# A change to a kernel

A Trainium2 kernel in raw Bass. Each change is traced through the code before it is run; then its result is given, and at the end why.

## The inputs

From the reference program:

~~~python
kernel_name = 'mk_cond_resid_d2_seqx_r4_0ec575'
~~~

The reference program's inputs, by name, type and shape:

~~~text
x: float32 [64, 64, 1024]
itok_B_8_3872: int32 [64]
itok_B_0_7: int32 [64]
L0_cond_log_dt: float32 [64]
L0_cond_C: float32 [64, 64, 2]
L0_cond_log_A_real: float32 [64, 64]
L0_cond_A_imag: float32 [64, 64]
L0_cond_D: float32 [64]
L1_cond_W: float32 [1024, 1024]
L1_cond_Wr: float32 [8, 1024]
L1_cond_A: float32 [8, 16, 1024]
L1_cond_B: float32 [8, 1024, 16]
~~~

## The kernel

This version passes the check below. Parts that the changes do not touch are left out, as marked.

~~~python
import math
from contextlib import ExitStack
from functools import partial
import concourse.bass as bass
from concourse import mybir
F32 = mybir.dt.float32
F32R = mybir.dt.float32r
I32 = mybir.dt.int32
U32 = mybir.dt.uint32
ALU = mybir.AluOpType
ACT = mybir.ActivationFunctionType
P = 128
SEQS, HEADS, LEN = 64, 64, 1024
MODES = 64
CH = LEN // P
# ... lines 16 to 26 left out
POWERS = SPAN + 1
CARRIED = CH - 1
EVENS, ODDS = slice(0, CARRIED, 2), slice(1, CARRIED - 1, 2)
KPITCH = 2 * P
DUO = 4
DUOS = HEADS // DUO
SQUARE, HALF = 32, LEN // 2
MAGIC = 1.5 * 2.0 ** 23
LN2_HI, LN2_LO = 0.693359375, -2.12194440054690583e-4
TWO_PI = 6.283185
def cond_resid_kernel(nc, x, lengths, languages, log_dt, C, log_A_real, A_imag, D, W, Wr, A, B, out):
# ... lines 38 to 40 left out
    with ExitStack() as ctx:
# ... lines 42 to 56 left out
        xt = [sb(f"xt{s}", [P, CH, P]) for s in range(2)]
        u_hi = [sb(f"u_hi{s}", [P, CH, P], F32R) for s in range(2)]
        u_lo = [sb(f"u_lo{s}", [P, CH, P], F32R) for s in range(2)]
# ... lines 60 to 65 left out
        state = sb("state", [P, 2, CARRIED, SEQS])
        swapped = sb("swapped", [P, 2, CARRIED - 1, SEQS])
        s_hi = sb("s_hi", [P, 2, CARRIED, SEQS], F32R)
        s_lo = sb("s_lo", [P, 2, CARRIED, SEQS], F32R)
# ... lines 70 to 77 left out
        warm = sb("warm", [P, 1])
        ratio = sb("ratio", [P, 1])
        half_sum = sb("half_sum", [P, 1])
        weight = sb("weight", [P, 2])
# ... lines 82 to 87 left out
        turn = sb("turn", [P, DUO, POWERS])
        angle = sb("angle", [P, DUO, POWERS])
# ... lines 90 to 100 left out
        toe_rows_back = [bass.AP(t[:, :, :].tensor, P - 1, [[2 * P, P], [P, 2], [-1, P]]) for t in toe]
        pick = sb("pick", [P, 2, 2])
        DT_RE, TURNS, CC_RE, CC_IM, A_RE, AA_RE, A_IM, AA_IM = range(8)
        tab = sb("tab", [P, 8, HEADS])
        gen_tab = sb("gen_tab", [P, 4, DUO])
        second_tab = sb("second_tab", [P, 2])
        scan_tab = sb("scan_tab", [P, 4, DUO])
        pos = sb("pos", [P, POWERS])
        phase = sb("phase", [P, 4])
# ... lines 110 to 124 left out
        dt_re, turns = par[:, 0, 0:MODES], par[:, 1, 0:MODES]
# ... lines 126 to 143 left out
        px = pb("px", [P, CH, P])
        pc = pb("pc", [P, 2, CH, SEQS])
        pmg = pb("pmg", [P, 4, 512])
        pm = pmg[:, 0:3, :]
# ... lines 148 to 158 left out
        W_, A_, WR_, B_ = range(4)
# ... lines 160 to 173 left out
        rows_in = [sem(f"rows_in{s}") for s in range(2)]
        toe_in = [sem(f"toe_in{s}") for s in range(2)]
        result_dma = [sem(f"result_dma{s}") for s in range(2)]
        px_full = sem("px_full")
        xt_ready, uhi_ready, ulo_ready = sem("xt_ready"), sem("uhi_ready"), sem("ulo_ready")
# ... lines 179 to 182 left out
        shi_ready, slo_ready = sem("shi_ready"), sem("slo_ready")
# ... lines 184 to 188 left out
        wt_full, whi_ready, wlo_ready = sem("wt_full"), sem("whi_ready"), sem("wlo_ready")
# ... lines 190 to 193 left out
        par_act, par_dve = sem("par_act"), sem("par_dve")
        prm_full, prm_ready = sem("prm_full"), sem("prm_ready")
        far_step, far_waved, far_magged, chunk_ready = sem("far_step"), sem("far_waved"), sem("far_magged"), sem("chunk_ready")
        gen_staged, scan_staged = sem("gen_staged"), sem("scan_staged")
        turn_ready, mag_ready = sem("turn_ready"), sem("mag_ready")
        angle_step, angle_ready = sem("angle_step"), sem("angle_ready")
        sin_ready, z_ready = sem("sin_ready"), sem("z_ready")
# ... lines 201 to 203 left out
        z_swapped, z2_ready = sem("z_swapped"), sem("z2_ready")
        k_ready, k_stored = sem("k_ready"), sem("k_stored")
        pad_stored = sem("pad_stored")
# ... lines 207 to 213 stand in the diff
        SCAN = 8
        SWAPS = 3
        DT_STEPS = 16
        A_STEPS = 24
        CC_STEPS = 48
        @block.sync
        def _(sp):
# ... lines 221 to 224 left out
            def load_rows(b, m):
                i, s = 2 * b + m, m % 2
                for h in range(2):
                    sp.dma_start(rows[s][h * SEQS:(h + 1) * SEQS, :],
                                 bass.AP(x.tensor, (2 * i + h) * LEN, [[HEADS * LEN, SEQS], [1, LEN]])
                                 ).then_inc(rows_in[s], 16)
            def load_blocks(b, m):
                i, s = 2 * b + m, m % 2
                for k in range(P // SQUARE):
                    for d in range(SEQS // SQUARE):
                        sp.dma_start(
                            rows[s][k * SQUARE:(k + 1) * SQUARE, d * HALF:(d + 1) * HALF].rearrange(
                                "p (n l) -> p n l", l=SQUARE),
                            bass.AP(x.tensor, 2 * i * LEN + k * SQUARE + d * (SQUARE * HEADS * LEN),
                                    [[HEADS * LEN, SQUARE], [P, 2 * CH], [1, SQUARE]])
                        ).then_inc(rows_in[s], 16)
# ... lines 241 to 295 left out
            sp.wait_ge(px_full, 1)
# ... lines 297 to 300 left out
            load_rows(0, 1)
# ... lines 302 to 304 left out
            with nc.allow_non_contiguous_dma(reason="four samples"):
                sp.dma_start(bass.AP(kpad_rows.tensor, P, [[KPITCH, DUO], [1, 1]]), k_first[0:DUO, :]
# ... lines 307 to 314 left out
            sp.wait_ge(px_full, 2)
            load_w(5)
            sp.wait_ge(wt_full, w_tile(0) + 1)
            load_w(4)
# ... lines 319 to 325 stand in the diff
            load_blocks(0, 4)
            sp.wait_ge(pm_free, 6)
# ... lines 328 to 338 left out
            def step(b, m, rows_left=True, first=False):
                if rows_left:
                    sp.wait_ge(xt_ready, 2 * b + m + 3)
                    load_blocks(b, m + 4)
                block_powers(b, m + 3, first)
# ... lines 344 to 350 stand in the diff
                for m in range(2):
                    step(b, m)
# ... lines 353 to 360 left out
                    sp.dma_start(bass.AP(out.tensor, (HEADS - 2 + h) * LEN + c0, [[HEADS * LEN, SEQS], [1, c1 - c0]]),
                                 result[1][h * SEQS:(h + 1) * SEQS, c0:c1]).then_inc(result_dma[1], 16)
# ... lines 363 to 368 stand in the diff
            vec.memset(ident[:, :], 0.0).then_inc(consts, 1)
            pool.wait_ge(consts, 1)
            vec.affine_select(out=ident[:, :], in_=ident[:, :], compare_op=ALU.not_equal, fill=1.0,
                              base=0, pattern=[[-1, P]], channel_multiplier=1).then_inc(ident_ready, 1)
            vec.iota(pos[:, :], [[-1, POWERS]], base=SPAN, channel_multiplier=0,
                     allow_small_or_imprecise_dtypes=True).then_inc(consts, 1)
            vec.iota(sample_no[:, :], [[P, CH]], base=0, channel_multiplier=1,
# ... lines 376 to 381 stand in the diff
            vec.tensor_copy(lang_f[:, :], lang_i[:, :]).then_inc(masks, 1)
            pool.wait_ge(masks, 2)
            for c in range(CH):
                ins = vec.tensor_scalar(valid[:, c, :], len_f[:, :], sample_no[:, c:c + 1], 0.0, ALU.subtract, ALU.max)
# ... lines 386 to 408 stand in the diff
                vec.tensor_copy(gen_tab[:, :, :], tab[:, DT_RE:CC_IM + 1, bass.ds(g * DUO, DUO)]
                                ).then_inc(gen_staged, 1)
            def stage_scan(g):
                vec.tensor_copy(scan_tab[:, :, :], tab[:, A_RE:AA_IM + 1, bass.ds(g * DUO, DUO)]
                                ).then_inc(scan_staged, 1)
            def stage_second(g):
                vec.tensor_copy(second_tab[:, :], tab[:, CC_IM, bass.ds(g * DUO + 2, 2)]).then_inc(second_staged, 1)
# ... lines 416 to 421 stand in the diff
                pool.wait_ge(scan, SCAN * (2 * b + 2))
                stage_scan(b + 1)
                pool.wait_ge(z2_turned, 2 * b + 1)
# ... lines 425 to 439 stand in the diff
                act.wait_ge(wt_full, k + 1)
                turned, hi = tile_views(k, w_hi, bt_hi)
                nc.scalar.activation(hi, turned, ACT.Copy).then_inc(whi_ready, 1)
            def copy_parameters(k, n):
                act.wait_ge(prm_full, n)
                nc.scalar.activation(tab[:, k:k + 2, :], par_psum(k).rearrange("p (k h) -> p k h", k=2), ACT.Copy
                                     ).then_inc(prm_ready, 1)
            def turns_of(g, staged, heads=range(DUO)):
                for h in heads:
                    ins = nc.scalar.activation(turn[:, h, :], pos[:, :], ACT.Identity, bias=phase[:, 0:1],
                                               scale=gen_scalar(TURNS, g, h, staged))
                if heads[-1] == DUO - 1:
                    ins.then_inc(turn_ready, 1)
            def magnitudes(g, staged, reused=False):
                if reused:
                    act.wait_ge(z_ready, g)
                for h in range(DUO):
                    ins = nc.scalar.activation(mag[:, h, :], pos[:, :], ACT.Exp,
                                               scale=gen_scalar(DT_RE, g, h, staged))
                ins.then_inc(mag_ready, 1)
            def waves(g):
                act.wait_ge(angle_ready, g + 1)
                nc.scalar.activation(angle[:, :, :], angle[:, :, :], ACT.Sin, scale=-TWO_PI).then_inc(sin_ready, 1)
            def swap_powers(g, heads=slice(0, DUO)):
                act.wait_ge(z_ready, g + 1)
                for out_half, in_half in (halves, halves[::-1]):
                    ins = nc.scalar.activation(z_swap[out_half, heads, :], Z[in_half, heads, 0:SPAN], ACT.Copy)
                return ins
# ... lines 468 to 479 left out
            def kernel_row(j):
                act.wait_ge(row_full, j + 1)
                nc.scalar.activation(k_row[j][:, :], row_psum[:, j, :], ACT.Copy).then_inc(k_ready, 1)
            def split_rows(b, m, first=False):
                i, s = 2 * b + m, m % 2
                act.wait_ge(px_full, i + 1)
                if not first:
                    act.wait_ge(ylo_ready, i - 1)
                nc.scalar.activation(xt[s][:, :, :], px[:, :, :], ACT.Copy).then_inc(xt_ready, 1)
                if not first:
                    act.wait_ge(conv_done, i - 1)
                nc.scalar.activation(u_hi[s][:, :, :], px[:, :, :], ACT.Copy).then_inc(uhi_ready, 1)
            def split_turned(b, m):
                i, s = 2 * b + m, m % 2
                act.wait_ge(xt_ready, i + 1)
                act.wait_ge(conv_done, i - 1)
                nc.scalar.activation(u_hi[s][:, :, :], xt[s][:, :, :], ACT.Copy).then_inc(uhi_ready, 1)
            def split_toe(b, m, back=toe_back, first=False):
                i, s = 2 * b + m, m % 2
                act.wait_ge(toe_in[s], 16 * (b + m // 2) + 16)
                if not first:
                    act.wait_ge(near_done, i)
                nc.scalar.activation(t_hi[:, :, :], back[s], ACT.Copy).then_inc(thi_ready, 1)
            def split_obs(b, m, first=False):
                i, s = 2 * b + m, m % 2
                act.wait_ge(z_ready, b + m // 2 + 1)
                if not first:
                    act.wait_ge(conv_done, i - 1)
                nc.scalar.activation(zo_hi[s][:, :, :], z_back[s], ACT.Copy, scale=sigma[:, 0:1]
                                     ).then_inc(zhi_ready, 1)
            def split_ctr(b, m):
                act.wait_ge(ct_full, 2 * b + m + 1)
                nc.scalar.activation(c_hi[:, :, :], ct_psum, ACT.Copy).then_inc(chi_ready, 1)
            def split_ct(b, m):
                act.wait_ge(ct_ready, 2 * b + (m - FIRST_BLOCKED + 1))
                nc.scalar.activation(c_hi[:, :, :], ct[:, :, :], ACT.Copy).then_inc(chi_ready, 1)
# ... lines 516 to 519 left out
            def copy_states(b, m, first=False):
                i = 2 * b + m
                act.wait_ge(v_full, i + 1)
                if not first:
                    act.wait_ge(slo_ready, i)
                nc.scalar.activation(state[:, :, EVENS, :], v_psum[:, :, EVENS, :], ACT.Copy).then_inc(evens_ready, 1)
                act.wait_ge(evens_ready, i + 1)
                swap_state(i, slice(0, CARRIED - 1, 2), state).then_inc(v_copied, 1)
            def swap_odd(b, m, n):
                i = 2 * b + m
                act.wait_ge(scan, SCAN * i + 2 * n + 2)
                swap_state(i, slice(2 * n + 1, 2 * n + 2), state).then_inc(swap_ready, 1)
            def split_states(b, m, first=False):
                i = 2 * b + m
                act.wait_ge(scan, SCAN * (i + 1))
                if not first:
                    act.wait_ge(conv_done, i)
                nc.scalar.activation(s_hi[:, :, :, :], state[:, :, :, :], ACT.Copy).then_inc(shi_ready, 1)
            def split_y(b, m):
                s = m % 2
                act.wait_ge(merged, 2 * b + m + 1)
                nc.scalar.activation(y_hi[s][:, :, :], xt[s][:, :, :], ACT.Copy).then_inc(yhi_ready, 1)
            def ratios(b, m):
                act.wait_ge(router, ROUTER * (2 * b + m) + 2)
                nc.scalar.activation(ratio[:, :], top[:, 0:1], ACT.Exp, scale=-1.0, bias=top[:, 1:2]
                                     ).then_inc(ratio_ready, 1)
            def split_gated(b, m):
                act.wait_ge(gt_full, 2 * b + m + 1)
                nc.scalar.activation(gt_hi[:, :], pg[:, 0:P], ACT.Copy).then_inc(gthi_ready, 1)
            def evacuate(b, m, j):
# ... lines 550 to 555 left out
                nc.scalar.activation(result[s][:, c0:c1], pm[:, n, 0:c1 - c0], ACT.Copy).then_inc(pm_free, 1)
# ... lines 557 to 561 left out
                                  result[s][h * SEQS:(h + 1) * SEQS, c0:c1]).then_inc(result_dma[s], 16)
            act.sem_inc(pm_free, 3)
            act.sem_inc(z2_turned, 1)
# ... lines 565 to 591 stand in the diff
            for q in range(2):
                nc.scalar.activation(far_wave[:, q, :, :], far_wave[:, q, :, :], ACT.Sin, scale=-TWO_PI,
                                     bias=phase[:, 2 + q:3 + q]).then_inc(far_waved, 1)
            copy_states(0, 0, first=True)
            weight(1)
            swap_odd(0, 0, 0)
            swap_powers(0, slice(2, 4))
            swap_odd(0, 0, 1)
# ... lines 600 to 617 stand in the diff
            weight(6)
            swap_odd(0, 1, 0)
            waves(1)
            weight(7)
            swap_odd(0, 1, 1)
            magnitudes(1, False, reused=True)
            swap_odd(0, 1, 2)
            weight(8)
            split_states(0, 1)
            weight(9)
            swap_powers(1)
            ratios(0, 0)
# ... lines 630 to 636 stand in the diff
            split_obs(0, 2)
            evacuate(0, 0, 0)
            evacuate(0, 0, 1)
            magnitudes(2, False, reused=True)
            split_obs(0, 3)
# ... lines 642 to 662 stand in the diff
                split_toe(b, m + 1)
                evacuate(b, m - 1, 2)
                if rows_left:
                    if m == 1:
                        split_obs(b, m + 2)
                    split_ct(b, m + 2)
                split_states(b, m + 1)
                if rows_left and m == 0:
                    split_obs(b, m + 2)
                if kernels and m == 1:
                    nc.scalar.activation(warm[:, :], phase[:, 0:1], ACT.Exp)
                ratios(b, m)
                if kernels and m == 0:
                    act.wait_ge(gen_staged, b)
                    turns_of(None, True)
                    magnitudes(None, True)
                if kernels and m == 1:
                    swap_powers(b + 2)
                    turn_powers(b + 2, True)
                if rows_left:
                    split_turned(b, m + 2)
# ... lines 684 to 710 left out
        def _(dve):
            n_par = [0]
            def par_step(ins, behind=0):
                n_par[0] += 1
                ins.then_inc(par_dve, 1)
                dve.wait_ge(par_dve, n_par[0] - behind)
# ... lines 717 to 719 left out
            vec.memset(phase[0:MODES, 0:1], 0.25)
            vec.memset(phase[MODES:P, 0:1], 0.0)
            vec.memset(phase[0:MODES, 1:2], 0.0)
            vec.memset(sigma[0:MODES, :], 1.0)
            vec.memset(sigma[MODES:P, :], -1.0)
            vec.memset(phase[MODES:P, 1:2], 0.25).then_inc(tables, 1)
            dve.wait_ge(tables, 1)
            for h in range(2):
                vec.memset(pick[0:MODES, h, h:h + 1], 1.0)
            vec.tensor_scalar(phase[:, 2:4], phase[:, 0:2], TWO_PI, None, ALU.mult).then_inc(tables, 1)
            def angles(g, more=1):
                dve.wait_ge(turn_ready, g + 1)
                vec.tensor_scalar(angle[:, :, :], turn[:, :, :], MAGIC, None, ALU.add).then_inc(angle_step, 1)
                dve.wait_ge(angle_step, g + 1 + more)
                vec.scalar_tensor_tensor(out=angle[:, :, :], in0=angle[:, :, :], scalar=MAGIC, in1=turn[:, :, :],
                                         op0=ALU.subtract, op1=ALU.subtract).then_inc(angle_ready, 1)
            def powers(g, first=False):
                dve.wait_ge(sin_ready, g + 1)
                dve.wait_ge(mag_ready, g + 1)
                if not first:
                    dve.wait_ge(zlo_ready, 2 * g)
                    dve.wait_ge(z_swapped, g)
                vec.tensor_tensor(Z[:, :, :], angle[:, :, :], mag[:, :, :], ALU.mult).then_inc(z_ready, 1)
            def exact_exp(out, x, n, behind):
                k, q, two_k = ex_k[:, 0:n], ex_q[:, 0:n], ex_2k[:, 0:n]
                yield par_step(vec.tensor_scalar(k, x, 1.0 / math.log(2.0), MAGIC, ALU.mult, ALU.add), behind)
                yield par_step(vec.tensor_scalar(k, k, MAGIC, -126.0, ALU.subtract, ALU.max), behind)
                yield par_step(vec.tensor_scalar(k, k, 127.0, None, ALU.min), behind)
                yield par_step(vec.scalar_tensor_tensor(out=out, in0=k, scalar=-LN2_HI, in1=x,
                                                        op0=ALU.mult, op1=ALU.add), behind)
                yield par_step(vec.scalar_tensor_tensor(out=out, in0=k, scalar=-LN2_LO, in1=out,
                                                        op0=ALU.mult, op1=ALU.add), behind)
# ... lines 752 to 784 left out
            dve.wait_ge(prm_ready, 1)
# ... lines 786 to 789 left out
            ins.then_inc(turn_ready, 1)
            angles(0, more=0)
            dve.wait_ge(par_act, 4)
# ... lines 793 to 809 left out
            powers(0, first=True)
            def far_turns():
                for f in range(2):
                    vec.tensor_scalar(far_turn[:, f, :], tab[:, TURNS, :], float(SPAN << f), None, ALU.mult
                                      ).then_inc(far_step, 1)
            def far_phases():
                dve.wait_ge(far_step, 2)
                for q in range(2):
                    vec.tensor_scalar(far_wave[:, q, :, :], far_turn[:, :, :], phase[:, q:q + 1], MAGIC, ALU.add, ALU.add
                                      ).then_inc(far_step, 1)
                dve.wait_ge(far_step, 4)
                vec.scalar_tensor_tensor(
                    out=far_wave[:, :, :, :].rearrange("p q f h -> p q (f h)"),
                    in0=far_wave[:, :, :, :].rearrange("p q f h -> p q (f h)"), scalar=MAGIC,
                    in1=far_turn[:, :, :].rearrange("p f h -> p (f h)").unsqueeze(1).to_broadcast([P, 2, 2 * HEADS]),
                    op0=ALU.subtract, op1=ALU.subtract).then_inc(far_step, 1)
            def low_weight(k):
                dve.wait_ge(whi_ready, k + 1)
# ... lines 828 to 844 stand in the diff
                    blocks = rows[s][:, d * HALF:(d + 1) * HALF].rearrange("p (h c l) -> p h c l", h=2, l=SQUARE)
                    ins = vec.transpose(turned, blocks)
                ins.then_inc(xt_ready, 1)
            def split_toe(b, m, back=toe_back):
                dve.wait_ge(thi_ready, 2 * b + m + 1)
                vec.tensor_tensor(t_lo[:, :, :], back[m % 2], t_hi[:, :, :].bitcast(F32), ALU.subtract
                                  ).then_inc(tlo_ready, 1)
            def split_obs(b, m):
                s = m % 2
                dve.wait_ge(zhi_ready, 2 * b + m + 1)
                vec.scalar_tensor_tensor(out=zo_lo[s][:, :, :], in0=z_back[s], scalar=sigma[:, 0:1],
                                         in1=zo_hi[s][:, :, :].bitcast(F32), op0=ALU.mult, op1=ALU.subtract
                                         ).then_inc(zlo_ready, 1)
            def split_ctr(b, m, kernel=True):
                i, s = 2 * b + m, m % 2
                dve.wait_ge(chi_ready, i + 1)
                if kernel:
                    vec.reduce_sum(k_col[s][:, :], ct_psum[:, :, 0:MODES], axis=mybir.AxisListType.X).then_inc(k_ready, 1)
                vec.tensor_tensor(c_lo[:, :, :], ct_psum, c_hi[:, :, :].bitcast(F32), ALU.subtract
                                  ).then_inc(clo_ready, 1)
# ... lines 865 to 889 left out
            def turn_first_powers():
                dve.wait_ge(prm_ready, 2)
                dve.wait_ge(z_ready, 1)
# ... lines 893 to 895 left out
            def rotate_first_powers(j):
                if j:
                    dve.wait_ge(z_swapped, 1)
                else:
                    dve.wait_ge(z_half, 2)
                for h in (2 * j, 2 * j + 1):
                    ins = vec.scalar_tensor_tensor(out=Z2[:, h, :], in0=z_swap[:, h, :],
                                                   scalar=gen_scalar(CC_IM, 0, h, False), in1=Z2[:, h, :],
                                                   op0=ALU.mult, op1=ALU.add)
                ins.then_inc((z2_half, z2_ready)[j], 1)
            def scan_states(b, m, staged=True):
                i = 2 * b + m
                start = SCAN * i
                def add(chunks, source, at, name, into=None):
# ... lines 910 to 935 left out
            def split_states(b, m):
                i = 2 * b + m
                dve.wait_ge(shi_ready, i + 1)
                vec.tensor_tensor(s_lo[:, :, :, :], state[:, :, :, :], s_hi[:, :, :, :].bitcast(F32), ALU.subtract
                                  ).then_inc(slo_ready, 1)
            def hold():
                vec.tensor_copy(held[:, :], lang_f[:, :])
            def merge(b, m, behind_conv=hold):
                i, s = 2 * b + m, m % 2
                dve.wait_ge(ulo_ready, i + 1)
                dve.wait_ge(conv_done, i + 1)
                behind_conv()
                for h in range(2):
                    ins = vec.copy_predicated(xt[s][:, :, h * SEQS:(h + 1) * SEQS], valid[:, :, :], pc[:, h, :, :])
                ins.then_inc(merged, 1)
            def split_y(b, m):
                i, s = 2 * b + m, m % 2
                dve.wait_ge(yhi_ready, i + 1)
                vec.tensor_tensor(y_lo[s][:, :, :], xt[s][:, :, :], y_hi[s][:, :, :].bitcast(F32), ALU.subtract
                                  ).then_inc(ylo_ready, 1)
            def route(b, m, behind_logits=hold, behind_top=hold):
# ... lines 957 to 960 left out
                vec.tensor_tensor(logits[:, :], gate[:, L0:L0 + EXPERTS], bias[:, :], ALU.add).then_inc(router, 1)
# ... lines 962 to 973 left out
                vec.reciprocal(weight[:, 0:1], half_sum[:, :]).then_inc(router, 1)
                dve.wait_ge(router, base + 6)
                vec.tensor_tensor(weight[:, 1:2], weight[:, 0:1], ratio[:, :], ALU.mult).then_inc(router, 1)
                vec.tensor_scalar(gate1[:, :], expert_no[:, :], top_no[:, 0:1], weight[:, 0:1],
                                  ALU.is_equal, ALU.mult)
                dve.wait_ge(router, base + 7)
                vec.tensor_scalar(gate2[:, :], expert_no[:, :], top_no[:, 1:2], weight[:, 1:2],
                                  ALU.is_equal, ALU.mult).then_inc(router, 1)
                dve.wait_ge(router, base + 8)
                vec.tensor_tensor(gates[:, :], gate1[:, :], gate2[:, :], ALU.add).then_inc(router, 1)
# ... lines 984 to 987 left out
            def split_gated(b, m):
                dve.wait_ge(gthi_ready, 2 * b + m + 1)
                vec.tensor_tensor(gt_lo[:, :], pg[:, 0:P], gt_hi[:, :].bitcast(F32), ALU.subtract
                                  ).then_inc(gtlo_ready, 1)
# ... lines 992 to 998 stand in the diff
            dve.wait_ge(tables, 2)
            vec.scalar_tensor_tensor(out=k_first[:, :], in0=k_first[:, :], scalar=1.0, in1=d_col[:, :],
                                     op0=ALU.add, op1=ALU.add).then_inc(tables, 1)
# ... lines 1002 to 1004 left out
            for half, q, row in ((halves[0], 0, A_RE), (halves[1], 1, A_RE), (halves[1], 0, A_IM)):
                vec.tensor_tensor(tab[half, row:row + 2, :], far_wave[half, q, :, :], far_mag[half, :, :], ALU.mult)
            vec.scalar_tensor_tensor(out=tab[halves[0], A_IM:A_IM + 2, :], in0=far_wave[halves[0], 1, :, :], scalar=-1.0,
                                     in1=far_mag[halves[0], :, :], op0=ALU.mult, op1=ALU.mult).then_inc(chunk_ready, 1)
            dve.wait_ge(chunk_ready, 1)
            scanning = scan_states(0, 0, staged=False)
            next(scanning)
# ... lines 1012 to 1024 stand in the diff
            merge(0, 0)
            split_y(0, 0)
            low_weight(4)
            low_weight(5)
            scanning = scan_states(0, 1, staged=False)
            next(scanning)
            split_toe(0, 1, toe_rows_back)
            split_obs(0, 1)
            low_weight(6)
            next(scanning)
            low_weight(7)
            next(scanning)
            powers(1)
            next(scanning)
            low_weight(8)
            low_weight(9)
            route(0, 0)
            low_weight(10)
# ... lines 1043 to 1053 stand in the diff
            split_obs(0, 3)
            split_ctr(0, 3)
            next(scanning)
# ... lines 1057 to 1073 stand in the diff
                if rows_left:
                    obs_split = partial(split_obs, b, m + 2)
                    early, late = (obs_split, toe_split) if m else (toe_split, obs_split)
# ... lines 1077 to 1079 left out
                    if kernels and m == 1:
                        powers(b + 2)
                    route(b, m, partial(kernel_column, m + 2), late)
                    turn_rows(b, m + 2)
                else:
                    route(b, m, behind_top=toe_split)
                split_states(b, m + 1)
                if rows_left:
                    split_rows(b, m + 2)
                if kernels and m == 0:
                    angles(b + 2)
                merge(b, m + 1, partial(split_gated, b, m))
# ... lines 1092 to 1096 left out
                if rows_left:
                    dve.wait_ge(scan_staged, b + m // 2 + 1)
                    scanning = scan_states(b, m + 2)
# ... lines 1100 to 1113 left out
        def _(pe):
            pe.wait_ge(ident_ready, 1)
            def turn_weight(k):
                what, place, n = TILE[k]
                loaded, staged = {W_: (w_in[n], w_rows[n]), A_: (a_in, a_rows), WR_: (wr_in, wr_rows),
# ... lines 1119 to 1121 left out
                if before:
                    pe.wait_ge(wlo_ready, before[-1] + 1)
# ... lines 1124 to 1144 left out
            def keep_busy(place, n):
                for _ in range(n):
                    nc.tensor.transpose(place, ident[:, :], ident[:, :])
            def kernel_row(j):
                if j:
                    pe.wait_ge(k_ready, j)
                for h in range(2):
                    ins = nc.tensor.matmul(row_psum[:, j, :], pick[:, h, :], Z2[:, 2 * j + h, :], start=h == 0,
                                           stop=h == 1, skip_group_check=True)
                ins.then_inc(row_full, 1)
# ... lines 1155 to 1159 left out
            def turn_rows(b, m, first=False):
                i, s = 2 * b + m, m % 2
                pe.wait_ge(rows_in[s], 32 * (b + m // 2 + 1))
                if not first:
                    pe.wait_ge(v_copied, i)
                    pe.wait_ge(scan, SCAN * (i - 1) + 1)
                for c in range(CH):
                    ins = nc.tensor.transpose(px[:, c, :], rows[s][:, c * P:(c + 1) * P], ident[:, :])
                ins.then_inc(px_full, 1)
# ... lines 1169 to 1174 left out
            def convolve(b, m, first=False):
                i, s = 2 * b + m, m % 2
                pe.wait_ge(uhi_ready, i + 1)
                pe.wait_ge(ulo_ready, i + 1)
# ... lines 1179 to 1189 left out
                pe.wait_ge(shi_ready, i + 1)
                pe.wait_ge(slo_ready, i + 1)
# ... lines 1192 to 1195 left out
            def control(b, m, alone=False):
# ... lines 1197 to 1200 left out
                pe.wait_ge(uhi_ready, i + 1)
                pe.wait_ge(ulo_ready, i + 1)
# ... lines 1203 to 1221 left out
            def project(b, m, j, c0=0, c1=CH):
# ... lines 1223 to 1234 left out
            def turn_gates(b, m, tables_split=None):
                pe.wait_ge(gated_ready, 2 * b + m + 1)
                if tables_split is not None:
# ... lines 1238 to 1248 left out
            pe.wait_ge(par_dve, A_STEPS)
            turn_parameters(0)
            turn_rows(0, 0, first=True)
            turn_weight(0)
            turn_weight(1)
# ... lines 1254 to 1260 stand in the diff
            pe.wait_ge(tables, 2)
            kernel_row(0)
            pe.wait_ge(xt_ready, 1)
            control(0, 0)
# ... lines 1265 to 1276 stand in the diff
            control(0, 1)
            wait_y(0, 0)
            pe.wait_ge(wlo_ready, 4)
            project(0, 0, 0, 0, 3)
            turn_weight(6)
            project(0, 0, 0, 3, 6)
            turn_weight(7)
            project(0, 0, 0, 6, 8)
# ... lines 1285 to 1287 left out
            pe.wait_ge(wlo_ready, w_tile(2) + 1)
            project(0, 0, 1, 0, 4)
            turn_weight(9)
            project(0, 0, 1, 4, 8)
            turn_weight(10)
            pe.wait_ge(wlo_ready, 10)
            convolve(0, 1)
            turn_gates(0, 0, 2)
            pe.wait_ge(wlo_ready, WTILES)
            turn_rows(0, 2)
            project(0, 0, 2, 0, 4)
# ... lines 1299 to 1301 left out
            project(0, 0, 2, 4, 7)
            add_loras(0, 0)
            project(0, 0, 2, 7, 8)
            add_lora(BANK_ORDER[2])
            control(0, 2)
# ... lines 1307 to 1320 stand in the diff
                project(b, m, 0)
                project(b, m, 1)
                turn_gates(b, m)
                convolve(b, m + 1)
                if rows_left:
                    control(b, m + 2, alone=True)
                project(b, m, 2, 0, 3)
                add_loras(b, m)
                project(b, m, 2, 3, 8)
# ... lines 1330 to 1337 left out
            project(LOOPS + 1, 1, 0)
            project(LOOPS + 1, 1, 1)
# ... lines 1340 to 1346 left out
def kernel(**inputs):
# ... lines 1348 to 1361 left out
~~~

## The check

Each version is built for the chip and then run in the instruction-level simulator with its race detector on. The run must end, and the outputs must be finite and agree with the reference within bounds. A version can fail by a data race, a semaphore race, a deadlock, NaN or inf, wrong values, a read of memory that it has not written, or a refusal by the build. The simulator fills memory that was never written with NaN and refuses most reads of bytes that still belong to an earlier tile. The race detector takes semaphore waits and drains, with what follows from them, as order. Queue order serves between TensorE's matmuls and transposes, except in the row-tile case below; on another engine it does not order a compute instruction's write after an earlier compute instruction's read, whatever the distance. It also counts as data races, when nothing orders them, two engines on one PSUM bank and 32-partition quadrant, reads included; two matmuls from different row tiles of one tiling mode into one bank and quadrant; and two Pool instructions in which different Q7 cores both read or both write the same 16 partitions, the cores being counted from each operand's start partition. A wait on an engine's compute instruction covers its earlier compute instructions. Most reads of SBUF or PSUM bytes last written under another tensor's name are refused, padding included.

## Change 1, to the kernel above

~~~diff
--- before.py
+++ after.py
@@ -207,7 +207,7 @@
         block = ctx.enter_context(nc.Block())
         LOOPS = PAIRS // 2 - 2
         START = 16
-        TURNED_BY_PE = 64
+        FIRST_LOADS = (64, 32 + 16 * 8)
         BLOCK_LOADS = 16 * 8
         FIRST_BLOCKED = 4
         ROUTER = 9
@@ -319,7 +319,7 @@
             sp.wait_ge(wt_full, w_tile(1) + 1)
             load_rows(0, 2)
             sp.wait_ge(wt_full, w_tile(5) + 1)
-            load_rows(0, 3)
+            load_blocks(0, 3)
             store_kernel(0, 2)
             load_toe(0, 2)
             sp.wait_ge(px_full, 3)
@@ -344,7 +344,7 @@
                 store_result(b, m)
                 store_kernel(b, m + 3)
                 load_toe(b, m + 3)
-            sp.wait_ge(px_full, 4)
+            sp.wait_ge(xt_ready, 4)
             load_blocks(0, 5)
             step(0, 1, rows_left=False, first=True)
             with sp.Fori(1, LOOPS) as b:
@@ -363,6 +363,15 @@
             store_last(0, range(2))
             store_last(1, range(2))
             store_last(2, range(1))
+        def scan_scalar(k, j, h, staged):
+            if staged:
+                n = 2 * (j % 2) + h
+                return scan_tab[:, k - A_RE, n:n + 1]
+            return tab[:, k, 2 * j + h:2 * j + h + 1]
+        def gen_scalar(k, g, h, staged):
+            if staged:
+                return gen_tab[:, k, h:h + 1]
+            return tab[:, k, DUO * g + h:DUO * g + h + 1]
         @block.gpsimd
         def _(pool):
             vec = nc.gpsimd
@@ -376,6 +385,10 @@
                      allow_small_or_imprecise_dtypes=True).then_inc(consts, 1)
             vec.iota(expert_no[:, :], [[1, EXPERTS]], base=0, channel_multiplier=0,
                      allow_small_or_imprecise_dtypes=True).then_inc(consts, 1)
+            pool.wait_ge(uhi_ready, 1)
+            pool.wait_ge(xt_ready, 1)
+            vec.tensor_tensor(u_lo[0][:, :, :], xt[0][:, :, :], u_hi[0][:, :, :].bitcast(F32), ALU.subtract
+                              ).then_inc(ulo_ready, 1)
             pool.wait_ge(small_in, 48)
             pool.wait_ge(consts, 4)
             vec.tensor_copy(len_f[:, :], len_i[:, :]).then_inc(masks, 1)
@@ -386,23 +399,42 @@
             ins.then_inc(masks, 1)
             vec.tensor_scalar(bias[:, :], expert_no[:, :], lang_f[:, :], LANG_BIAS, ALU.is_equal, ALU.mult
                               ).then_inc(masks, 1)
+            def turns_of(g):
+                pool.wait_ge(prm_ready, 1)
+                pool.wait_ge(angle_ready, g)
+                for h in range(DUO):
+                    ins = vec.tensor_scalar(turn[:, h, :], pos[:, :], gen_scalar(TURNS, g, h, False), phase[:, 0:1],
+                                            ALU.mult, ALU.add)
+                ins.then_inc(turn_ready, 1)
+            def angles(g):
+                pool.wait_ge(turn_ready, g + 1)
+                pool.wait_ge(z_ready, g)
+                vec.tensor_scalar(angle[:, :, :], turn[:, :, :], MAGIC, None, ALU.add).then_inc(angle_step, 1)
+                pool.wait_ge(angle_step, 2 * g)
+                vec.tensor_scalar(angle[:, :, :], angle[:, :, :], MAGIC, None, ALU.subtract).then_inc(angle_step, 1)
+                pool.wait_ge(angle_step, 2 * g + 1)
+                vec.tensor_tensor(angle[:, :, :], angle[:, :, :], turn[:, :, :], ALU.subtract).then_inc(angle_ready, 1)
+            def split_rows(b, m):
+                i, s = 2 * b + m, m % 2
+                pool.wait_ge(xt_ready, i + 1)
+                pool.wait_ge(uhi_ready, i + 1)
+                pool.wait_ge(ulo_ready, i)
+                vec.tensor_tensor(u_lo[s][:, :, :], xt[s][:, :, :], u_hi[s][:, :, :].bitcast(F32), ALU.subtract
+                                  ).then_inc(ulo_ready, 1)
+            def split_states(b, m):
+                pool.wait_ge(shi_ready, 2 * b + m + 1)
+                vec.tensor_tensor(s_lo[:, :, :, :], state[:, :, :, :], s_hi[:, :, :, :].bitcast(F32), ALU.subtract
+                                  ).then_inc(slo_ready, 1)
+            turns_of(1)
             pool.wait_ge(b_in, 32)
             for o in range(8):
                 vec.tensor_copy(b_sorted[:, o, :, :], b_rows[:, :, o, :]).then_inc(b_ready, 1)
-            pool.wait_ge(xt_ready, 2)
-            pool.wait_ge(uhi_ready, 2)
-            pool.wait_ge(ulo_ready, 1)
-            vec.tensor_tensor(u_lo[1][:, :, :], xt[1][:, :, :], u_hi[1][:, :, :].bitcast(F32), ALU.subtract
-                              ).then_inc(ulo_ready, 1)
-            pool.wait_ge(turn_ready, 2)
-            vec.tensor_scalar(angle[:, :, :], turn[:, :, :], MAGIC, None, ALU.add).then_inc(angle_step, 1)
-            pool.wait_ge(angle_step, 2)
-            vec.tensor_scalar(angle[:, :, :], angle[:, :, :], MAGIC, None, ALU.subtract).then_inc(angle_step, 1)
-            pool.wait_ge(angle_step, 3)
-            vec.tensor_tensor(angle[:, :, :], angle[:, :, :], turn[:, :, :], ALU.subtract).then_inc(angle_ready, 1)
-            pool.wait_ge(shi_ready, 2)
-            vec.tensor_tensor(s_lo[:, :, :, :], state[:, :, :, :], s_hi[:, :, :, :].bitcast(F32), ALU.subtract
-                              ).then_inc(slo_ready, 1)
+            angles(1)
+            split_rows(0, 1)
+            turns_of(2)
+            split_states(0, 1)
+            angles(2)
+            split_rows(0, 2)
             pool.wait_ge(prm_ready, 2)
             pool.wait_ge(chunk_ready, 1)
             def stage_gen(g):
@@ -416,6 +448,7 @@
             pool.wait_ge(scan, SCAN * 2)
             stage_scan(1)
             stage_second(2)
+            split_rows(0, 3)
             with pool.Fori(1, LOOPS) as b:
                 pool.wait_ge(z2_turned, 2 * b)
                 stage_gen(b + 2)
@@ -425,15 +458,6 @@
                 stage_second(b + 2)
             pool.wait_ge(scan, SCAN * (2 * LOOPS + 2))
             stage_scan(LOOPS + 1)
-        def scan_scalar(k, j, h, staged):
-            if staged:
-                n = 2 * (j % 2) + h
-                return scan_tab[:, k - A_RE, n:n + 1]
-            return tab[:, k, 2 * j + h:2 * j + h + 1]
-        def gen_scalar(k, g, h, staged):
-            if staged:
-                return gen_tab[:, k, h:h + 1]
-            return tab[:, k, DUO * g + h:DUO * g + h + 1]
         @block.scalar
         def _(act):
             def weight(k):
@@ -565,27 +589,27 @@
             act.sem_inc(z_stored, START)
             for s in range(2):
                 act.sem_inc(result_dma[s], START)
-            act.wait_ge(par_dve, A_STEPS)
+            act.wait_ge(par_dve, DT_STEPS)
             act.wait_ge(tables, 2)
-            nc.scalar.activation(sin1, turns, ACT.Sin, scale=TWO_PI).then_inc(par_act, 1)
-            nc.scalar.activation(sin_half, turns, ACT.Sin, scale=TWO_PI / 2).then_inc(par_act, 1)
-            copy_parameters(0, 1)
             nc.scalar.activation(expo, dt_re, ACT.Exp).then_inc(par_act, 1)
             nc.scalar.activation(tanh_half, dt_re, ACT.Tanh, scale=0.5).then_inc(par_act, 1)
+            copy_parameters(0, 1)
             act.wait_ge(consts, 3)
             act.wait_ge(prm_ready, 1)
             magnitudes(0, False)
             for f in range(2):
                 nc.scalar.activation(far_mag[:, f, :], tab[:, DT_RE, :], ACT.Exp, scale=float(SPAN << f)
                                      ).then_inc(far_magged, 1)
+            act.wait_ge(par_dve, A_STEPS)
+            nc.scalar.activation(sin1, turns, ACT.Sin, scale=TWO_PI).then_inc(par_act, 1)
+            nc.scalar.activation(sin_half, turns, ACT.Sin, scale=TWO_PI / 2).then_inc(par_act, 1)
+            act.wait_ge(px_full, 1)
+            nc.scalar.activation(u_hi[0][:, :, :], px[:, :, :], ACT.Copy).then_inc(uhi_ready, 1)
             waves(0)
+            nc.scalar.activation(xt[0][:, :, :], px[:, :, :], ACT.Copy).then_inc(xt_ready, 1)
             copy_parameters(CC_RE, 2)
             swap_powers(0, slice(0, 2)).then_inc(z_half, 1)
-            act.wait_ge(px_full, 1)
-            nc.scalar.activation(u_hi[0][:, :, :], px[:, :, :], ACT.Copy).then_inc(uhi_ready, 1)
             split_ctr(0, 0)
-            act.wait_ge(ulo_ready, 1)
-            nc.scalar.activation(xt[0][:, :, :], px[:, :, :], ACT.Copy).then_inc(xt_ready, 1)
             kernel_row(0)
             weight(0)
             act.wait_ge(far_step, 5)
@@ -600,18 +624,16 @@
             turn_second_powers()
             swap_odd(0, 0, 2)
             split_obs(0, 0, first=True)
-            split_ctr(0, 1)
-            kernel_row(1)
             split_toe(0, 0, toe_rows_back, first=True)
             split_states(0, 0, first=True)
             weight(2)
+            split_rows(0, 1, first=True)
+            split_ctr(0, 1)
+            kernel_row(1)
             weight(3)
-            split_rows(0, 1, first=True)
-            turns_of(1, False, range(0, 2))
+            weight(4)
             split_y(0, 0)
-            weight(4)
             weight(5)
-            turns_of(1, False, range(2, 4))
             copy_states(0, 1)
             split_toe(0, 1, toe_rows_back)
             split_obs(0, 1, first=True)
@@ -630,7 +652,6 @@
             weight(10)
             turn_powers(1, False)
             split_gated(0, 0)
-            turns_of(2, False)
             split_rows(0, 2)
             split_y(0, 1)
             split_ctr(0, 2)
@@ -642,21 +663,22 @@
             evacuate(0, 0, 2)
             copy_states(0, 2)
             split_ctr(0, 3)
-            for n in range(3):
-                swap_odd(0, 2, n)
+            swap_odd(0, 2, 0)
+            waves(2)
+            swap_odd(0, 2, 1)
+            split_turned(0, 3)
+            swap_odd(0, 2, 2)
+            nc.scalar.activation(warm[:, :], phase[:, 0:1], ACT.Exp)
+            ratios(0, 1)
             split_states(0, 2)
-            ratios(0, 1)
-            waves(2)
             split_toe(0, 2)
+            swap_powers(2)
             split_gated(0, 1)
-            split_rows(0, 3)
-            swap_powers(2)
             turn_powers(2, False)
+            split_y(0, 2)
+            copy_states(0, 3)
             evacuate(0, 1, 0)
             evacuate(0, 1, 1)
-            copy_states(0, 3)
-            split_y(0, 2)
-            nc.scalar.activation(warm[:, :], phase[:, 0:1], ACT.Exp)
             for n in range(3):
                 swap_odd(0, 3, n)
             def step(b, m, rows_left=True, kernels=True):
@@ -828,17 +850,15 @@
                 turned, hi = tile_views(k, w_hi, bt_hi)
                 vec.tensor_tensor(tile_views(k, w_lo, bt_lo)[1], turned, hi.bitcast(F32), ALU.subtract
                                   ).then_inc(wlo_ready, 1)
-            def split_rows(b, m, source=None):
-                i, s = 2 * b + m, m % 2
-                if source is None:
-                    dve.wait_ge(xt_ready, i + 1)
-                    source = xt[s]
+            def split_rows(b, m):
+                i, s = 2 * b + m, m % 2
+                dve.wait_ge(xt_ready, i + 1)
                 dve.wait_ge(uhi_ready, i + 1)
-                vec.tensor_tensor(u_lo[s][:, :, :], source[:, :, :], u_hi[s][:, :, :].bitcast(F32), ALU.subtract
+                vec.tensor_tensor(u_lo[s][:, :, :], xt[s][:, :, :], u_hi[s][:, :, :].bitcast(F32), ALU.subtract
                                   ).then_inc(ulo_ready, 1)
             def turn_rows(b, m):
                 i, s = 2 * b + m, m % 2
-                dve.wait_ge(rows_in[s], TURNED_BY_PE + BLOCK_LOADS * (b + m // 2 - 1))
+                dve.wait_ge(rows_in[s], FIRST_LOADS[s] + BLOCK_LOADS * (b + m // 2 - 1))
                 dve.wait_ge(ylo_ready, i - 1)
                 for d in range(SEQS // SQUARE):
                     turned = xt[s][:, :, :].rearrange("p c (h d b) -> p h c d b", h=2, b=SQUARE)[:, :, :, d, :]
@@ -992,7 +1012,6 @@
             turn_first_powers()
             rotate_first_powers(0)
             far_turns()
-            split_rows(0, 0, source=px)
             split_ctr(0, 0, kernel=False)
             far_phases()
             dve.wait_ge(d_in, 16)
@@ -1012,13 +1031,13 @@
             low_weight(1)
             next(scanning)
             next(scanning)
-            rotate_first_powers(1)
+            split_obs(0, 0)
             next(scanning)
-            split_obs(0, 0)
-            split_ctr(0, 1, kernel=False)
             split_toe(0, 0, toe_rows_back)
             split_states(0, 0)
+            rotate_first_powers(1)
             low_weight(2)
+            split_ctr(0, 1, kernel=False)
             low_weight(3)
             dve.wait_ge(masks, 4)
             dve.wait_ge(xt_ready, 1)
@@ -1043,11 +1062,10 @@
             rotate_powers(1, False)
             split_gated(0, 0)
             merge(0, 1)
-            angles(2)
-            split_rows(0, 2)
             split_y(0, 1)
             split_ctr(0, 2)
             split_obs(0, 2)
+            turn_rows(0, 3)
             dve.wait_ge(scan_staged, 1)
             scanning = scan_states(0, 2)
             next(scanning)
@@ -1057,17 +1075,13 @@
             next(scanning)
             next(scanning)
             route(0, 1)
+            powers(2)
+            split_toe(0, 2)
             split_states(0, 2)
-            split_toe(0, 2)
-            powers(2)
-            split_gated(0, 1)
-            split_rows(0, 3)
-            merge(0, 2)
             rotate_pair(2, 0, [gen_scalar(CC_IM, 2, h, False) for h in range(2)])
-            scanning = scan_states(0, 3)
-            next(scanning)
+            merge(0, 2, partial(split_gated, 0, 1))
             split_y(0, 2)
-            for _ in scanning:
+            for _ in scan_states(0, 3):
                 pass
             def step(b, m, rows_left=True, kernels=True, ahead=True):
                 toe_split = partial(split_toe, b, m + 1)
@@ -1254,7 +1268,7 @@
             pe.wait_ge(par_dve, CC_STEPS)
             pe.wait_ge(prm_ready, 1)
             turn_parameters(CC_RE)
-            keep_busy(pm[:, 2, 0:P], 10)
+            keep_busy(pm[:, 2, 0:P], 14)
             pe.wait_ge(z2_half, 1)
             pe.wait_ge(prm_ready, 2)
             turn_powers(0, 0, first=True)
@@ -1265,12 +1279,12 @@
             turn_weight(2)
             turn_rows(0, 1)
             keep_busy(pg[:, 0:P], 24)
+            pe.wait_ge(wlo_ready, 2)
+            convolve(0, 0, first=True)
             turn_powers(0, 1)
             kernel_row(1)
             pe.wait_ge(k_ready, 2)
             turn_weight(3)
-            pe.wait_ge(wlo_ready, 2)
-            convolve(0, 0, first=True)
             turn_weight(4)
             pe.wait_ge(merged, 1)
             turn_weight(5)
@@ -1307,14 +1321,14 @@
             turn_powers(0, 3)
             wait_y(0, 1)
             project(0, 1, 0)
-            turn_rows(0, 3)
             project(0, 1, 1)
             project(0, 1, 2, 0, 4)
             turn_gates(0, 1, 4)
             convolve(0, 2)
+            control(0, 3, alone=True)
+            project(0, 1, 2, 4, 6)
             add_loras(0, 1)
-            control(0, 3)
-            project(0, 1, 2, 4, 8)
+            project(0, 1, 2, 6, 8)
             add_lora(BANK_ORDER[2])
             def step(b, m, rows_left=True):
                 wait_y(b, m)
~~~

### Trace

1. Hunks in order.
- Constants: `FIRST_LOADS = (64, 160)` replaces `TURNED_BY_PE`.
- SP: tile 3 comes by `load_blocks(0, 3)`. The `px_full, 4` wait becomes `xt_ready, 4`.
- Scalar helpers move above the Pool block.
- Pool: gains the u_lo split of tile 0, `turns_of(1)`, `turns_of(2)`, `angles(2)`, and u_lo for tiles 2 and 3. It touches turn, angle, u_lo, `angle_step`, `angle_ready`, `turn_ready` and `ulo_ready`.
- ACT: parameter activations are reordered, xt[0] is written earlier, turns_of(1) and turns_of(2) are dropped, and `split_turned(0, 3)` replaces `split_rows(0, 3)`.
- DVE: `split_rows` loses `source`, and `turn_rows` uses `FIRST_LOADS[s]`. Calls for u_lo of tiles 0, 2 and 3 and for `angles(2)` go; `turn_rows(0, 3)` comes.
- PE: `keep_busy` 14, convolve(0,0) earlier, turn_rows(0,3) gone, `control(0, 3, alone=True)`.

2. Do the load counts fit? `load_rows` adds 2*16 = 32, and `load_blocks` adds 4*2*16 = 128. Slot 1 has tile 1 at 32, tile 3 at 160 and tile 5 at 288. DVE `turn_rows(0, 3)` waits for 160 + 128*(0+1-1) = 160, and tile 5 for 288. Slot 0 has 64 after tiles 0 and 2, and 192 for tile 4. PE waits for 32 for tile 1, and `load_blocks(0, 3)` is issued after `px_full, 2`, so its bytes cannot fill that count. `load_blocks(0, 5)` needs rows[1] read by the tile 3 transpose, and `sp.wait_ge(xt_ready, 4)` states that. The counts agree.

3. Can xt_ready be met by the wrong increment? ACT gives 1, 2 and 3; DVE gives 4 from `turn_rows(0, 3)`. On DVE that call follows `split_ctr(0, 2)`, which waits `chi_ready` 3. ACT raises that after `split_rows(0, 2)`, and such a wait covers ACT's earlier instructions. The old readers of xt[1] are covered: Pool's u_lo by `ulo_ready` 2 in `merge(0, 1)`, ACT's y_hi by `yhi_ready` 2, and DVE's own y_lo by the wait for `ylo_ready` i-1 = 2.

4. Is ulo_ready ordered where Pool hands over to DVE? Pool gives 1 to 4, each after `pool.wait_ge(ulo_ready, i)`. The fifth is DVE's `split_rows(1, 2)`, after `uhi_ready` 5. ACT gives that in `split_turned(1, 2)`, which in step (1,0) follows `act.wait_ge(gen_staged, b)` with b = 1. The first `gen_staged` comes inside Pool's loop, after `split_rows(0, 3)`. So the fourth precedes the fifth.

5. Early Pool and ACT work. Tile 0's u_lo reads xt[0] after `xt_ready` 1 and u_hi[0] after `uhi_ready` 1. `turns_of(1)` reads pos (consts 4 waited), tab (prm_ready 1) and phase; ACT waited `tables` 2 before the copy behind prm_ready 1. It overwrites turn after `angle_ready` 1, when DVE's angles(0) has read it. The pointer scalars are [P,1] SBUF operands, which Pool may read. The reordered activations feed `par_act`; the printed wait is for 4, all of them. Earlier uses in lines 752 to 784 are left out.

6. Does the start deadlock? Pool runs angles(1), split_rows(0,1), turns_of(2), split_states(0,1), angles(2), split_rows(0,2). ACT `waves(1)` needs angle_ready 2, raised before Pool waits on the states. DVE `powers(1)` needs sin_ready 2 and gives z_ready 2, which `angles(2)` awaits. The early `convolve(0, 0)` needs slo_ready 1: `split_states(0, 0)` on DVE now stands before `rotate_first_powers(1)`, and the ACT split of states stands before `split_ctr(0, 1)`. No cycle shows in printed lines.

7. angle_step counts, since the number of increments per angles call differs by engine. DVE's version has one increment:
`vec.tensor_scalar(angle..., MAGIC...).then_inc(angle_step, 1)`, then `dve.wait_ge(angle_step, g + 1 + more)`, then the `scalar_tensor_tensor` that reads angle as in0. Pool's version has two.
- Before the change: DVE angles(0) gives 1. Pool's gives 2 and 3. DVE angles(2) gives 4 and waits 2+1+1 = 4. DVE angles(3) gives 5 and waits 5. The waits were exact.
- After: DVE angles(0) gives 1 and waits 1. Pool angles(1) gives 2 and waits 2g = 2, then gives 3 and waits 3. Pool angles(2) gives 4 and waits 4, then gives 5 and waits 5. All exact so far.
- DVE angles(3), from `angles(b + 2)` in step (1,0): its own increment takes the value from 5 to 6, while the wait is for 3+1+1 = 5.

8. Does anything else hold the second DVE instruction? `def angles(g, more=1)` is in no hunk, and the step calls `angles(b + 2)` without `more`. The value was already 5 before DVE's first instruction: DVE passed `turn_ready` 4, which ACT gives after `gen_staged` 1, which Pool gives after angles(2). So the wait is satisfied at once on every schedule. The two instructions stand back to back: the first writes all of `angle`, the second reads all of it. The Trainium skill's VectorE page says that the pipeline DRAIN does not make a same-engine read-after-write safe, and that a semaphore is needed. Here the semaphore wait no longer covers the write.

9. Is this only the first trip? At b = 2, g = 4: the increment gives 7, the wait is for 6. At the last trip the deficit is still one. Every steady trip is exposed.

10. Remaining places. Tile 3 no longer passes through px, and no printed wait asks for px_full 4 any longer. `control(0, 3, alone=True)` depends on lines 1197 to 1221, left out. `split_turned(0, 3)` waits conv_done 2, so u_hi[1] is free.

11. Weighing: the loads, the ulo_ready hand-over and the start order close. The moved `angles(2)` adds one increment to `angle_step` that DVE's later waits do not count. The unordered write and read of `angle` on VectorE in the first looped step is certain on every schedule, so a data race report is forecast ahead of any wrong value.

Verdict before the run: it fails with a data race (chance of passing: 4 in 100).

### Result

The version failed with a data race.

~~~text
RaceCondition: Single-core race (core 0)
READ(angle) without proper synchronization with prior op WRITE(angle) which is DVE instruction #242, but this READ is only synchronized with DVE instructions through #239.
Prior Instruction I-1545 : DVE TensorScalarPtr wait:S[turn_ready]>=R[DVE_tmp_1542] out=[dt.float32@angle_set:[[516, 128], [1, 516]]] in=[dt.float32@turn_set:[[516, 128], [1, 516]], 12582912] op0=AluOpType.add reverse0=False op1=AluOpType.bypass reverse1=False apply_transpose=False is_tensor_scalar_addr=False is_scalar_tensor_tensor=False is_tensor_tensor_scan=False negate_second_output=False  update:S[angle_step]++1
Current Instruction I-1549 : DVE TensorScalarPtr wait:S[angle_step]>=R[DVE_tmp_1546] out=[dt.float32@angle_set:[[516, 128], [1, 516]]] in=[dt.float32@angle_set:[[516, 128], [1, 516]], 12582912, dt.float32@turn_set:[[516, 128], [1, 516]]] op0=AluOpType.subtract reverse0=False op1=AluOpType.subtract reverse1=False apply_transpose=False is_tensor_scalar_addr=False is_scalar_tensor_tensor=True is_tensor_tensor_scan=False negate_second_output=False  update:S[angle_ready]++1
~~~

## Trying a fix

Step 7 found this fault and step 8 its reach: I-1545 is DVE's MAGIC add (#242), and I-1549 is the scalar_tensor_tensor whose angle_step wait does not cover it; the read is synchronized with DVE only through #239. Both in-place Pool calls must be counted, so the default more has to be 2; angles(0) keeps its explicit 0.

~~~diff
--- before.py
+++ after.py
@@ -750,5 +750,5 @@
                 vec.memset(pick[0:MODES, h, h:h + 1], 1.0)
             vec.tensor_scalar(phase[:, 2:4], phase[:, 0:2], TWO_PI, None, ALU.mult).then_inc(tables, 1)
-            def angles(g, more=1):
+            def angles(g, more=2):
                 dve.wait_ge(turn_ready, g + 1)
                 vec.tensor_scalar(angle[:, :, :], turn[:, :, :], MAGIC, None, ALU.add).then_inc(angle_step, 1)
~~~

The looped wait becomes g + 3: 6 for g = 3 and 7 for g = 4, exactly the value after DVE's own increment on each trip. The increment stands before the wait on the same engine, so no deadlock comes from it. angles(0, more=0) still waits for 1, and Pool's waits are untouched. What remains is a second fault behind the first, likely in the reordered tile 3 work or in left-out PE lines; the printed counts close. Chance of passing: 80 in 100.

The patched version passed the check.

The run confirms that the looped waits of 6 and 7 close the race and that the check finds no second fault; the patched version was not run on a chip. The patch cures the fault: the wait again covers DVE's own write, with no more order than the pair needs. It gives up no overlap and no part of the change. No other printed place needs mending, since `angles(0, more=0)` already passes its own count.

## Why change 1 failed

The deciding rule is that a wait orders a read after a write only if it cannot be met without the increment of the write itself, of a later compute instruction of its engine, or of an instruction ordered after the write. It rests on the check, which takes semaphore waits as order, and on the VectorE page that step 8 names. Before the change `angles(2)` ran on DVE with one increment, so the default `more=1` was exact for every later call.

The stale cases on that page are a scalar operand and a tile's tail, while here the whole tile is read from its start, so harm on a chip is unclear (not run).

The trace in hindsight. Steps 7 and 8 decided it. Their counts recompute exactly, and step 9's 7 against 6 also holds.

Step 4 is false in "Pool gives 1 to 4, each after `pool.wait_ge(ulo_ready, i)`". The first, for tile 0, waits only for `uhi_ready` 1 and `xt_ready` 1; the other three have the `ulo_ready` wait. The hand-over argument survives.

Steps 5 and 10 left doubts on lines left out (752 to 784, and 1197 to 1221). The patched version keeps `control(0, 3, alone=True)` and the reordered activations, so the check accepts both.

To carry over. When a call moves to an engine whose version of the routine increments a shared semaphore a different number of times, recount every later wait on it, loop trips included, and check that each wait exceeds every value that the semaphore can reach without the increment of its producer, of a later compute instruction of the producer's engine, or of an instruction ordered after that producer.
